# A change to a kernel

A Trainium2 kernel in raw Bass. Each change is traced through the code before it is run; then its result is given, and at the end why.

## The inputs

From the reference program:

~~~python
kernel_name = 'mk_adaln_d2_jaxref_r8_57b593'
~~~

The reference program's inputs, by name, type and shape:

~~~text
L0_attn_hidden_states: float32 [4, 256, 256]
L0_attn_W_qkvz: float32 [256, 12288]
L0_attn_W_ba: float32 [256, 64]
L0_attn_conv_w: float32 [8192, 4]
L0_attn_dt_bias: float32 [32]
L0_attn_A_log: float32 [32]
L0_attn_norm_weight: float32 [128]
L0_attn_W_out: float32 [4096, 256]
L0_ffn_wq_gate: int32 [704, 256]
L0_ffn_s_gate: float32 [704]
L0_ffn_wq_up: int32 [704, 256]
L0_ffn_s_up: float32 [704]
L0_ffn_wq_down: int32 [256, 704]
L0_ffn_s_down: float32 [256]
L0_c: float32 [4, 256]
L0_wmod: float32 [256, 1536]
L1_attn_wq: float32 [256, 256]
L1_attn_wk: float32 [256, 256]
L1_attn_wv: float32 [256, 256]
L1_attn_wo: float32 [256, 256]
L1_ffn_factors: float32 [8, 256, 256]
L1_ffn_bias: float32 [256]
L1_c: float32 [4, 256]
L1_wmod: float32 [256, 1536]
~~~

## The kernel

This version passes the check below. Parts that the changes do not touch are left out, as marked.

~~~python
import concourse.bass as bass
from concourse import mybir
from contextlib import ExitStack
import numpy as np
F32 = mybir.dt.float32
BF16 = mybir.dt.bfloat16
F32R = mybir.dt.float32r
I32 = mybir.dt.int32
ALU = mybir.AluOpType
ACT = mybir.ActivationFunctionType
AX = mybir.AxisListType
B, T, D = 4, 256, 256
P = 128
NC = T // P
# ... lines 15 to 32 left out
def build(nc, x_d, wqkvz_d, wba_d, convw_d, dtb_d, alog_d, nw_d, wout_d, wg_d, sg_d, wu_d, su_d, wd_d, sd_d,
# ... lines 34 to 36 left out
    def sem(name):
        if name not in sems:
            sems[name] = outer.enter_context(nc.semaphore(name))
        return sems[name]
    def wait(eng, name, value):
        if isinstance(value, int) and value <= 0:
            return
        eng.wait_ge(sem(name), value)
# ... lines 45 to 51 left out
    with outer:
        def sb(name, shape, dt=F32, ctx=outer):
            return ctx.enter_context(nc.sbuf_tensor(name, shape, dt))
        bank = [outer.enter_context(nc.psum_tensor(f"bank{i}", [P, 512], F32)) for i in range(8)]
# ... lines 56 to 73 left out
        ident = eye[:, 0:P]
# ... lines 75 to 80 left out
        def ln_norm(dve, i, b):
            dve.wait_ge(sem("ln_rstd"), 2 * (i * B + b + 1))
            for t in range(NC * b, NC * (b + 1)):
                nc.vector.tensor_scalar(xn[:, t, :], x[:, t, :], mv[:, t, 0:1], rstd[:, t:t + 1],
                                        ALU.subtract, ALU.mult).then_inc(sem("ln_norm"), 1)
# ... lines 86 to 92 left out
        def ln_power(pool, i, b):
            ts = slice(NC * b, NC * (b + 1))
            pool.wait_ge(sem("ln_mv"), i * NT + NC * (b + 1))
            nc.gpsimd.tensor_scalar(vare[:, ts], mv[:, ts, 1], 1e-5, None, ALU.add).then_inc(sem("ln_rstd"), 1)
# ... lines 97 to 101 left out
        def ln_turn(pe, i, b, banks=(0, 1)):
# ... lines 103 to 105 left out
            for k in range(KC):
                for c in range(NC):
                    last = nc.tensor.transpose(bank[banks[b % 2]][:, k * T + c * P:k * T + (c + 1) * P],
                                               xn[:, NC * b + c, k * P:(k + 1) * P], ident)
# ... lines 110 to 125 left out
        with ExitStack() as early:
            rvz = sb("rvz", [P, KC, 2 * R * DK], ctx=early)
            wvz0 = [sb(f"wvz_{half}0", [P, KC, 2 * R * DK], F32R, ctx=early) for half in ("hi", "lo")]
            sqk = [sb(f"sqk{i}", [P, 2, T], ctx=early) for i in range(2)]
# ... lines 130 to 134 left out
            hh, hl = (sb(name, [P, KC, B * T], F32R, ctx=early) for name in ("hh", "hl"))
        area_a, area_b = (sb(f"area_{c}", [P, 4608]) for c in "ab")
        area_c = sb("area_c", [P, B * 6 * R * P])
        area_d = sb("area_d", [P, 2 * KC * B * T])
        def part(area, lo, shape, dt=F32):
            n = 1
            for size in shape:
                n *= size
            a = area[:, lo:lo + n]
            a = a if dt == F32 else a.bitcast(dt)
            names = "abcd"[:len(shape)]
            if len(shape) > 1:
                a = a.rearrange(f"p ({' '.join(names)}) -> p {' '.join(names)}", **dict(zip(names[1:], shape[1:])))
            return a
        wT, dT = [part(area_a, i * 1536, [KC, HT * P]) for i in range(2)], part(area_a, 2 * 1536, [HT, D])
        wraw, draw = [part(area_b, i * 1536, [HT, D], I32) for i in range(2)], part(area_b, 2 * 1536, [KC, HID], I32)
        wnat, dnat = [part(area_b, i * 1536, [HT, D]) for i in range(2)], part(area_b, 2 * 1536, [KC, HID])
        gsil = part(area_b, 2 * 1536, [2, T])
        wn1, wT1, hT2 = (part(area_c, i * 2048, shape) for i, shape in enumerate(([4, KC, D], [4, KC, D], [KC, B * T])))
        gates = part(area_d, 0, [2, 2, B, D])
        def rows(m):
            return P if m < HT - 1 else HREM
        def residual(ch, t_out, b, branch, layer, m, mark):
            g = gates[:, layer, m, b, :].unsqueeze(1).broadcast_to([P, NC, D])
            nc.vector.wait_ge(sem(f"gate_in{layer}"), 32)
            wait(nc.vector, mark, b)
            ch.after(nc.vector.tensor_tensor(t_out, branch, g, ALU.mult))
            xv = x[:, NC * b:NC * (b + 1), :]
            nc.vector.tensor_tensor(xv, xv, t_out, ALU.add).then_inc(sem(mark), 1)
        acc = xn
        with ExitStack() as s1:
            wvz = [wvz0, [sb(f"wvz_{half}1", [P, KC, 2 * R * DK], F32R, ctx=s1) for half in ("hi", "lo")]]
            wo = [sb(f"wo{p}", [P, R, D], ctx=s1) for p in range(2)]
            alb = [alb0[:], x[:].rearrange("p t d -> p (t d)").rearrange("p (r n) -> p r n", r=R)]
            cw = [sb(f"cw{p}", [P, 4, TAPS], ctx=s1) for p in range(2)]
            bet = [sb(f"bet{p}", [P, NT, R], ctx=s1) for p in range(2)]
# ... lines 171 to 177 stand in the diff
            ss = [sb(f"ss{i}", [P, 4], ctx=s1) for i in range(2)]
            ro = [sb(f"ro{i}", [P, 4], ctx=s1) for i in range(2)]
            rcn = [sb(f"rcn{i}", [P, 2], ctx=s1) for i in range(2)]
            cj = [sb(f"cj{i}", [P, NC, R], ctx=s1) for i in range(2)]
            vsc = [sb(f"vsc{p}", [P, B, 4], ctx=s1) for p in range(2)]
            E1 = [sb(f"E1_{i}", [P, R, T], ctx=s1) for i in range(2)]
            E2 = [sb(f"E2_{i}", [P, R, P], ctx=s1) for i in range(2)]
            BP1 = sb("BP1", [P, RING - B, 6 * R, P], ctx=s1)
            def bp_of(kh, b):
                n = (kh * B + b + RING - 1) % RING
                return BP0[:, n] if n < B else BP1[:, n - B]
            DT = sb("DT", [2 * SLOTS, BLK, BLK], ctx=s1)
            Dm, Tt = DT[0:SLOTS], DT[SLOTS:2 * SLOTS]
            Tn = sb("Tn", [SLOTS, BLK, BLK], ctx=s1)
            tmp = sb("tmp", [SLOTS, 256], ctx=s1)
            U = sb("U", [P, B, NC * R, HALF], ctx=s1)
            UT = sb("UT", [P, B, NC * R, P], ctx=s1)
            A1 = sb("A1", [P, B * NC * R, BLK], ctx=s1)
            A2 = sb("A2", [P, 2 * NC * R, HALF], ctx=s1)
            zs = hT[:].rearrange("p k n -> p (k n)").rearrange("p (b c n) -> p b c n", b=B, c=NC)
            Vs = sb("Vs", [P, B, NC, R, DK], ctx=s1)
            R2 = sb("R2", [P, R, DK], ctx=s1)
            Y = sb("Y", [P, NC, R, DK], ctx=s1)
            og = sb("og", [P, NC, R, DK + 1], ctx=s1)
            ogn = sb("ogn", [P, NC, R, DK], ctx=s1)
            junk = sb("junk", [P, DK + 1], ctx=s1)
            OTs = sb("OTs", [P, R, NC, P], ctx=s1)
            wsc = sb("wsc", [P, 3, HT], ctx=s1)
            rt = sb("rt2", [P, NC, D], ctx=s1)
            hact = [part(area_b, b * 1536, [HT, T]) for b in range(2)]
            hact += [BP1[:].rearrange("p b z t -> p (b z t)")[:, b * 1536:(b + 1) * 1536].rearrange("p (m t) -> p m t", m=HT) for b in range(2)]
            craw = rt[0:B]
            csil = sb("csil", [P, 2, KC, B], ctx=s1)
            lent = ogn[:].rearrange("p c h d -> p (c h d)")
            wba = lent[:, 0:KC * 2 * NVH].rearrange("p (k n) -> p k n", k=KC)
            dtb, alog, ea = (lent[:, KC * 2 * NVH + i * NVH:KC * 2 * NVH + (i + 1) * NVH] for i in range(3))
            wmod = BP1[:, 0:B].rearrange("p b z t -> p (b z t)").rearrange("p (l k n) -> p l k n", l=2, k=KC)
            gx, gn, gu, gw, gl, gd = (Vs[:].rearrange("p b c h d -> p (b c h d)")[:, i * NT * NVH:(i + 1) * NT * NVH]
                                      .rearrange("p (t h) -> p t h", t=NT) for i in range(6))
            alpT = DT[SLOTS:SLOTS + NVH].rearrange("s j i -> s (j i)")
            gcol = modT[:].rearrange("p l n b -> p (l n b)").rearrange("p (g r) -> p g r", g=4)[:, :, 2 * KC * B:3 * KC * B]
            gabs = sb("gabs", [P, 4, KC * B], ctx=s1)
            gpos = sb("gpos", [P, 4, KC * B], ctx=s1)
            bQK, bG1, bG2, bV, bVT, bF, bX, bO = bank
            bZ, bOT, bU = bV, bVT, bO
            NTS = 2 + 2 * (BLK - 1)
            def at(kh, b, per, k=0):
                return kh * (B * per) + (b * per + k)
            LEAD_QK, LEAD_GRAM, LEAD_VZ = 2 * B + 1, 2 * B, 3
            NG = NKH * B
            def shift(kh, b, n):
                dk, bb = divmod(b + n, B)
                return kh + dk, bb
            def exists(kh, b, n):
                return not isinstance(kh, int) or 0 <= B * kh + b + n < NG
            PARTS = ((0, hh), (1, hh), (0, hl))
            def pe_qk(kh, p, b, t):
                if t == 0:
                    if b == 0:
                        wait(nc.tensor, "wqk_split", kh + 1)
                    wait(nc.tensor, "conv_qk", at(kh, b, 6))
                for k in range(KC):
                    for n, (w, h) in enumerate(PARTS):
                        last = nc.tensor.matmul(bQK[:, t * T:(t + 1) * T], wqk[p][w][:, k, t * DK:(t + 1) * DK],
                                                h[:, k, b * T:(b + 1) * T], start=(k + n == 0), stop=(k == KC - 1 and n == 2))
                if t == 1:
                    last.then_inc(sem("qk_mm"), 1)
            def pe_gram0(kh, p, b):
# ... lines 246 to 261 stand in the diff
                    if b == 0:
                        wait(nc.tensor, "wvz_split", kh + 1)
                    wait(nc.tensor, "conv_v", at(kh, b, 6))
                    wait(nc.tensor, "silu_z", at(kh, b, 1))
                for k in ks:
                    for n, (w, h) in enumerate(PARTS):
                        last = nc.tensor.matmul(bV[:, t * T:(t + 1) * T], wvz[p][w][:, k, t * DK:(t + 1) * DK],
                                                h[:, k, b * T:(b + 1) * T], start=(k + n == 0), stop=(k == KC - 1 and n == 2))
                if t == 1 and KC - 1 in ks:
                    last.then_inc(sem("v_mm"), 1)
            def pe_z(kh, p, b, c):
                if c == 0:
                    wait(nc.tensor, "conv_v", at(kh, b, 6, 6))
                for k in range(KC):
                    for n, (w, h) in enumerate(PARTS):
                        last = nc.tensor.matmul(bZ[:, c * 256:(c + 1) * 256], h[:, k, b * T + c * P:b * T + (c + 1) * P],
                                                wvz[p][w][:, k, R * DK:2 * R * DK], start=(k + n == 0), stop=(k == KC - 1 and n == 2))
                if c == 1:
                    last.then_inc(sem("z_mm"), 1)
            def pe_vt(kh, p, b, turned):
                wait(nc.tensor, "silu_v", at(kh, b, 1, 1))
                wait(nc.tensor, "vs", at(kh, b, 2))
                wait(nc.tensor, "ots", turned)
                for c in range(NC):
                    for h in range(R):
                        n = c * R + h
                        last = nc.tensor.transpose(bVT[:, n * P:(n + 1) * P], sv[b % 2][:, h, c * P:(c + 1) * P], ident)
                last.then_inc(sem("vt"), 1)
            HS = float(HD) ** -0.5
            def block_of(kh, b, h, x, c, i):
                if c == 0:
                    return bp_of(kh, b)[:, (0 if x else 4 * R) + 2 * h + i, :]
                return bp_of(kh, b)[:, 2 * R + 2 * h + 1 - x, :]
            U_MM, U_EV = 5, 8
            def slots(bs):
                return [(b, m, *divmod(m, R), b * NC * R + m) for b in bs for m in range(NC * R)]
            def pe_merge_diag(kh):
# ... lines 299 to 364 left out
            def pe_ot(kh, p, b, scaled):
                wait(nc.tensor, "ogn", at(kh, b, 4, 4))
                wait(nc.tensor, "vs", min(scaled, 2 * NG))
                for h in range(R):
                    for c in range(NC):
                        n = h * NC + c
                        last = nc.tensor.transpose(bOT[:, n * P:(n + 1) * P], ogn[:, c, h, :], ident)
# ... lines 372 to 386 left out
            def pe_turn_up(j, i, pair):
                bk = prep_bank(j)
# ... lines 389 to 391 left out
                for m in (2 * pair, 2 * pair + 1):
                    wait(nc.tensor, "deq", i * HT + m + 1)
                    for k in range(KC):
                        last = nc.tensor.transpose(bk[:, k * T + m % 2 * P:k * T + m % 2 * P + rows(m)],
                                                   wnat[i][0:rows(m), m, k * P:(k + 1) * P], ident[0:rows(m), 0:rows(m)])
                last.then_inc(sem("prep_mm"), 1)
            def pe_turn_down(j, pair):
                bk = prep_bank(j)
                wait(nc.tensor, "deq", 2 * HT + KC)
                for m in (2 * pair, 2 * pair + 1):
                    for k in range(KC):
                        last = nc.tensor.transpose(bk[0:rows(m), m % 2 * T + k * P:m % 2 * T + (k + 1) * P], dnat[:, k, m * P:m * P + rows(m)], ident)
                last.then_inc(sem("prep_mm"), 1)
            def pe_turn_w1(j, i):
                bk = prep_bank(j)
                wait(nc.tensor, "w1_in", 64)
                for k in range(KC):
                    for m in range(KC):
                        last = nc.tensor.transpose(bk[:, k * D + m * P:k * D + (m + 1) * P], wn1[:, i, m, k * P:(k + 1) * P], ident)
# ... lines 411 to 476 left out
            def pe_step(kh, p, b):
                qk, gram, vz, vt, last = (beside(kh, p, b, n) for n in (LEAD_QK, LEAD_GRAM, LEAD_VZ, LEAD_VZ - 1, -1))
                zl = late_z(kh, p, b)
                now = at(kh, b, 1)
                if gram:
                    pe_gram0(*gram)
                if last and merges(last[2]):
                    pe_o(*last, 1)
                if gram:
                    pe_gram1(*gram)
# ... lines 487 to 514 left out
                    pe_merge_64(kh, None, 1)
                    pe_solve(kh, p, b, 1)
                    if vt:
                        pe_vt(*vt, now)
                    pe_solve(kh, p, b, 2)
                    pe_o(kh, p, b, 0)
                else:
                    pe_solve(kh, p, b, 0)
                    pe_behind_solve(kh, b)
                    if zl:
                        pe_z(*zl, 0)
                        pe_z(*zl, 1)
                    if vt:
                        pe_vt(*vt, now - 1)
                    if qk:
                        pe_qk(*qk, 0)
                        pe_qk(*qk, 1)
                    pe_solve(kh, p, b, 1)
                    if vz:
                        pe_v(*vz, 0)
                        pe_v(*vz, 1)
                    pe_before_ot(kh, b)
                    pe_ot(*last, 2 * (now + 3))
                    pe_solve(kh, p, b, 2)
                    pe_o(kh, p, b, 0)
                    pe_f(*last, 0)
                    pe_o(kh, p, b, 1)
                    if kh == NKH - 1 and b == B - 1:
                        pe_turn_w1(12, 3)
                    pe_f(*last, 1)
            def act_tap0(kh, p, b, name, bk, dst, first):
                wait(nc.scalar, name + "_mm", at(kh, b, 1, 1))
                wait(nc.scalar, "silu_" + name, at(kh, b, 1))
                for t in range(2):
                    nc.scalar.activation(dst[:, 1 - t if name == "qk" else t, :], bk[:, t * T:(t + 1) * T], ACT.Copy,
                                         scale=cw[p][:, first + t, TAPS - 1:TAPS]).then_inc(sem("tap0_" + name), 1)
# ... lines 551 to 561 stand in the diff
                nc.scalar.activation(zs[:, b].rearrange("p c n -> p (c n)"), bZ[:], ACT.Silu).then_inc(sem("silu_z"), 1)
            def act_silu_v(kh, p, b):
                wait(nc.scalar, "conv_v", at(kh, b, 6, 6))
                wait(nc.scalar, "vt", at(kh, b, 1, -1))
                nc.scalar.activation(sv[b % 2][:], cv[:], ACT.Silu).then_inc(sem("silu_v"), 1)
            def act_vs(kh, p, b):
                wait(nc.scalar, "vt", at(kh, b, 1, 1))
                wait(nc.scalar, "vpow", kh + 1)
                for c in range(NC):
                    nc.scalar.activation(Vs[:, b, c], bVT[:, c * 256:(c + 1) * 256].rearrange("p (h d) -> p h d", h=R), ACT.Copy,
                                         scale=vsc[p][:, b, 2 + c:3 + c]).then_inc(sem("vs"), 1)
            def act_y(kh, p, b, c):
                n = 0 if c == 0 else 2
                wait(nc.scalar, "x_mm", at(kh, b, 3, n + 1))
                if c == 0:
                    wait(nc.scalar, "o", at(kh, b, 2))
                nc.scalar.activation(Y[:, c], bX[:, n % 2 * 256:n % 2 * 256 + 256].rearrange("p (h d) -> p h d", h=R),
                                     ACT.Copy).then_inc(sem("y"), 1)
            def act_merge_diag(kh):
                wait(nc.scalar, "u_mm", kh * U_MM + 1)
                nc.scalar.activation(A1[:].rearrange("p s n -> p (s n)"), bU[:], ACT.Copy, scale=-1.0).then_inc(sem("u_evac"), 1)
            def act_merge_32(kh):
                wait(nc.scalar, "u_mm", kh * U_MM + 2)
                for dst, r in ((U[32:64, :, :, 0:32], slice(32, 64)), (UT[64:96, :, :, 96:128], slice(64, 96)), (UT[0:32, :, :, 32:64], slice(0, 32))):
                    nc.scalar.activation(dst, bU[r, :].rearrange("p (b m n) -> p b m n", b=B, m=NC * R), ACT.Copy).then_inc(sem("u_evac"), 1)
            def act_merge_low(kh, g):
                wait(nc.scalar, "u_mm", kh * U_MM + 3 + g)
                nc.scalar.activation(A2[64:128].rearrange("p s n -> p (s n)"), bU[64:128, :], ACT.Copy, scale=-1.0).then_inc(sem("u_evac"), 1)
            def act_merge_high(kh, g):
                wait(nc.scalar, "u_mm", kh * U_MM + 4 + g)
                nc.scalar.activation(UT[0:64, 2 * g:2 * g + 2, :, 64:128], bU[0:64, :].rearrange("p (b m n) -> p b m n", b=2, m=NC * R),
                                     ACT.Copy).then_inc(sem("u_evac"), 1)
            def act_ss(kh, p, b):
                wait(nc.scalar, "ro", at(kh, b, 1, -1))
                for c in range(NC):
                    wait(nc.scalar, "og", at(kh, b, 2, c + 1))
                    for h in range(R):
                        n = c * R + h
                        wait(nc.scalar, "ss", at(kh, b, 4, n))
                        nc.scalar.activation(junk[:], og[:, c, h, :], ACT.Square, accum_out=ss[b % 2][:, n:n + 1]).then_inc(sem("ss"), 1)
# ... lines 602 to 717 left out
                        act_turned_w1(12, 3)
            def dve_tap(kh, p, b, name, bk, dst, first, s):
                for t in range(2):
                    if s == 1:
                        wait(nc.vector, "tap0_" + name, at(kh, b, 2, 2))
                    else:
                        wait(nc.vector, "conv_" + name, at(kh, b, 6, 2 * (s - 2) + t + 1))
                    d = dst[:, 1 - t if name == "qk" else t, s:T]
                    nc.vector.scalar_tensor_tensor(d, bk[:, t * T:(t + 1) * T - s], cw[p][:, first + t, TAPS - 1 - s:TAPS - s], d,
                                                   ALU.mult, ALU.add).then_inc(sem("conv_" + name), 1)
            def dve_scan(kh, p, b, n):
                if kh == 0:
                    wait(nc.vector, "alb_act", b + 1)
                elif b == 0 and n == 0:
                    wait(nc.vector, f"alb_in{p}", (kh - p) * 8 + 16 * p)
                h, i = n % R, b % 2
                wait(nc.vector, "bp", at(kh, b, 4, -4))
                if n < R:
                    nc.vector.tensor_tensor_scan(E1[i][:, h, :], alb[p][:, h, b * T:(b + 1) * T], eye[:], 0.0,
                                                 ALU.mult, ALU.add).then_inc(sem("scan"), 1)
                else:
                    nc.vector.tensor_tensor_scan(E2[i][:, h, :], alb[p][:, h, b * T + P:(b + 1) * T], ident, 0.0,
                                                 ALU.mult, ALU.add).then_inc(sem("scan"), 1)
            def dve_split_qk(kh, p):
                wait(nc.vector, "wqk_high", kh + 1)
                nc.vector.tensor_tensor(wqk[p][1][:], rqk[:], wqk[p][0][:].bitcast(F32), ALU.subtract).then_inc(sem("wqk_split"), 1)
            def dve_split_vz(kh, p):
                wait(nc.vector, "wvz_high", kh + 1)
                nc.vector.tensor_tensor(wvz[p][1][:], rvz[:], wvz[p][0][:].bitcast(F32), ALU.subtract).then_inc(sem("wvz_split"), 1)
            def splits(kh, p, b, split_qk, split_vz):
                if kh and exists(kh + 1, 0, 0):
                    split_vz(kh + 1, 1 - p)
                if exists(kh + 3, 0, 0):
                    split_qk(kh + 3, 1 - p)
            def dve_bet(kh, p):
                src = beta[:, :, kh * R:kh * R + R] if isinstance(kh, int) else beta[:, :, bass.ds(kh * R, R)]
# ... lines 754 to 768 stand in the diff
                    wait(nc.vector, "cj", at(kh, b, 1, 1))
                    wait(nc.vector, "scan", at(kh, b, 4, 4))
                for h in range(R):
                    if c == 0:
                        dst = bp_of(kh, b).rearrange("p (z n) t -> p z (n t)", z=3)[:, 0:3:2, 2 * h * P:2 * (h + 1) * P]
                        g, e = bG1[:].rearrange("p (x t) -> p x t", x=2), E1[i][:, h, :].unsqueeze(1).broadcast_to([P, 2, T])
                    else:
                        dst = bp_of(kh, b)[:, 2 * R + 2 * h:2 * R + 2 * (h + 1), :]
                        g, e = bG2[:, 0:2 * P].rearrange("p (x t) -> p x t", x=2), E2[i][:, h, :].unsqueeze(1).broadcast_to([P, 2, P])
                    nc.vector.scalar_tensor_tensor(dst, g, cj[i][:, c, h:h + 1], e, ALU.mult, ALU.mult).then_inc(sem("bp"), 1)
            def dve_r2(kh, p, b):
                wait(nc.vector, "x_mm", at(kh, b, 3, 2))
                nc.vector.tensor_tensor(R2[:], Vs[:, b, 1], bX[:, 256:512].rearrange("p (h d) -> p h d", h=R), ALU.subtract).then_inc(sem("r2"), 1)
            def dve_og(kh, p, b):
                for c in range(NC):
                    wait(nc.vector, "o", at(kh, b, 2, 2))
                    wait(nc.vector, "silu_z", at(kh, b, 1, 1))
                    if c == 0:
                        wait(nc.vector, "ogn", at(kh, b, 4))
                    nc.vector.scalar_tensor_tensor(og[:, c, :, 0:DK], bO[:, c * 256:(c + 1) * 256].rearrange("p (h d) -> p h d", h=R),
                                                   vsc[p][:, b, c:c + 1], zs[:, b, c, :].rearrange("p (h d) -> p h d", h=R), ALU.mult, ALU.mult).then_inc(sem("og"), 1)
            def dve_acc(kh, p, b):
                wait(nc.vector, "f", at(kh, b, 1, 1))
                a = acc[:, NC * b:NC * (b + 1), :].rearrange("p c d -> p (c d)")
                wait(nc.vector, "acc", at(kh, b, 1, 1 - B))
                nc.vector.tensor_tensor(a, a, bF[:], ALU.add).then_inc(sem("acc"), 1)
            def dve_step(kh, p, b):
                qk, gram, vz, last = (beside(kh, p, b, n) for n in (LEAD_QK, LEAD_GRAM, LEAD_VZ, -1))
                def taps_qk(n):
                    if qk:
                        dve_tap(*qk, "qk", bQK, cqk, 0, n)
                def taps_v(n):
                    if vz:
                        dve_tap(*vz, "v", bV, cv, 2, n)
                def scans(g, lo, hi):
                    for n in range(lo, hi):
                        dve_scan(*g, n)
                ahead = [beside(kh, p, b, LEAD_GRAM + n) for n in range(3)]
                def scans_ahead(n, lo=0, hi=2 * R):
                    if ahead[n]:
                        scans(ahead[n], lo, hi)
                if gram and gram[2] == 0:
                    dve_bet(gram[0], gram[1])
                if gram:
# ... lines 813 to 820 stand in the diff
                    dve_r2(kh, p, b)
                    if b == 2:
                        scans_ahead(1, R, 2 * R)
                for taps in (taps_v, taps_qk) if merges(b) else (taps_qk, taps_v):
                    for n in range(1, TAPS):
                        taps(n)
                if not merges(b):
                    dve_og(kh, p, b)
                if last:
                    dve_acc(*last)
                if merges(b):
                    scans_ahead(1)
                    dve_r2(kh, p, b)
                    scans_ahead(2)
                    splits(kh, p, b, dve_split_qk, dve_split_vz)
                    dve_og(kh, p, b)
            def dve_dequant(i, m):
                wait(nc.vector, "ffn_w_in", 160)
                if i < 2:
                    w, q, sc = wnat[i][0:rows(m), m, :], wraw[i][0:rows(m), m, :], wsc[0:rows(m), i, m:m + 1]
                else:
                    w, q, sc = dnat[:, m, :], draw[:, m, :], wsc[:, 2, m:m + 1]
                nc.vector.tensor_scalar(w, q, -128.0, sc, ALU.add, ALU.mult).then_inc(sem("deq"), 1)
            def dve_hact(b, m):
                n, r = HT * b + m, rows(m)
                wait(nc.vector, "up_mm", n + 1)
                wait(nc.vector, "gsil", n + 1)
                nc.vector.tensor_tensor(hact[b][0:r, m, :], gsil[0:r, n % 2, :], bank[2 + n % 2][0:r, 0:T], ALU.mult).then_inc(sem("hact"), 1)
            def dve_behind(kh, b, ch):
                if kh == NKH - 2 and b >= 2:
                    for m in range(HT):
                        dve_dequant(b - 2, m)
                if kh < NKH - 1:
                    return
                if b == 0:
                    for m in range(KC):
                        dve_dequant(2, m)
                if b >= 2:
                    ln_norm(nc.vector, 1, b - 2)
                if b >= 1:
                    nc.vector.wait_ge(sem(f"x_in{b - 1}"), 32)
                    nc.vector.wait_ge(sem("acc"), at(NKH - 1, b, 1))
                    residual(ch, rt[:], b - 1, acc[:, NC * (b - 1):NC * b, :], 0, 0, "res0a")
# ... lines 864 to 870 stand in the diff
                wait(nc.gpsimd, "ss", at(kh, b, 4, 4))
                wait(nc.gpsimd, "ogn", at(kh, b, 4, -4))
                nc.gpsimd.tensor_tensor(ro[b % 2][:], ss[b % 2][:], mhalf[:, 0:4], ALU.pow).then_inc(sem("ro"), 1)
            SPLIT = ((0, 14), (14, 18), (18, 25), (25, BLK - 1))
            def pool_step_done(ins, value):
                ins.then_inc(sem("t_step"), 1)
                wait(nc.gpsimd, "t_step", value)
            def pool_inverse_start(kh):
                wait(nc.gpsimd, "t_out0", kh * 32)
                wait(nc.gpsimd, "t_turned", 2 * kh)
                pool_step_done(nc.gpsimd.memset(Tn[:], 0.0), kh * NTS + 1)
                pool_step_done(nc.gpsimd.affine_select(out=Tn[:], in_=Tn[:], compare_op=ALU.not_equal, fill=1.0, base=0,
                                                       pattern=[[1, BLK], [-1, BLK]], channel_multiplier=0), kh * NTS + 2)
            def pool_inverse(kh, lo, hi):
                if lo == 0 and hi > 0:
                    wait(nc.gpsimd, "blk_in", (kh + 1) * 16)
                for j in range(lo, hi):
                    r, c = BLK - 1 - j, j + 1
                    t = tmp[:, 0:r * c].rearrange("p (i c) -> p i c", c=c)
                    pool_step_done(nc.gpsimd.tensor_tensor(t, Dm[:, j, j + 1:BLK].unsqueeze(2).broadcast_to([SLOTS, r, c]),
                                                           Tn[:, j, 0:c].unsqueeze(1).broadcast_to([SLOTS, r, c]), ALU.mult),
                                   kh * NTS + 2 * j + 3)
                    pool_step_done(nc.gpsimd.tensor_tensor(Tn[:, j + 1:BLK, 0:c], Tn[:, j + 1:BLK, 0:c], t, ALU.subtract),
                                   kh * NTS + 2 * j + 4)
            def pool_step(kh, p, b):
                if kh + 1 < NKH:
                    pool_inverse(kh + 1, *SPLIT[b])
                if b == B - 1 and kh + 2 < NKH:
                    pool_inverse_start(kh + 2)
                pool_ro(kh, p, b)
                if b == 0 and kh + 1 < NKH:
                    pool_vpow(kh + 1, 1 - p)
            def sp_load_qk(kh):
                p = kh % 2
                wait(nc.sync, "wqk_split", kh)
                wait(nc.sync, "conv_qk", at(kh - 1, 0, 6))
# ... lines 907 to 962 left out
            block = s1.enter_context(nc.Block())
            @block.sync
            def _(sp):
                for l, c_d in enumerate((c0_d, c1_d)):
# ... lines 967 to 1004 left out
                def load_ffn():
# ... lines 1006 to 1008 left out
                    for i, (w_d, s_d) in enumerate(((wg_d, sg_d), (wu_d, su_d))):
# ... lines 1010 to 1052 left out
                for i, w_d in enumerate((wq1_d, wk1_d, wv1_d, wo1_d)):
# ... lines 1054 to 1058 left out
            def _(pe):
                pe.wait_ge(sem("const"), 3)
                pe.wait_ge(sem("c_in"), 32)
                for l in range(2):
                    for k in range(KC):
                        n = l * KC + k
                        last = nc.tensor.transpose(bank[2][:, n * B:(n + 1) * B], craw[:, l, k * P:(k + 1) * P], ident[0:B, 0:B])
                last.then_inc(sem("c_tr"), 1)
                pe.wait_ge(sem("csil"), 1)
                def modulation(l, ms, bk=bF):
                    for m in ms:
                        for j in range(KC):
                            n = m * KC + j
                            for k in range(KC):
                                last = nc.tensor.matmul(bk[:, (l * MODS * KC + n) * B:(l * MODS * KC + n + 1) * B],
# ... lines 1074 to 1083 left out
                def spread_alpha(b):
                    wait(pe, "alb_act", b - 1)
                    for r in range(R):
                        for c in range(NC):
                            last = nc.tensor.matmul(bank[5 + b % 2][:, r * T + c * P:r * T + (c + 1) * P],
                                                    gx[:, NC * b + c, r:r + 1].broadcast_to([P, P]), ident, start=True, stop=True)
                    last.then_inc(sem("alb_mm"), 1)
                def turn_alpha(h):
                    for t in range(4 * h, 4 * (h + 1)):
                        last = nc.tensor.transpose(bank[4 - h][0:NVH, t % 4 * P:(t % 4 + 1) * P], gx[:, t, :], ident)
# ... lines 1094 to 1180 left out
            def _(act):
# ... lines 1182 to 1184 left out
                def place_mod(l, m, bk=bF):
                    src = bk[:, (l * MODS + m) * half:(l * MODS + m + 1) * half]
# ... lines 1187 to 1271 left out
                    if b == 1:
                        place_h(3)
                        act.wait_ge(sem("og"), 2 * NG)
                    ln_place(act, 2, b - 1, 1, 0, 1, (4, 5))
            @block.vector
            def _(dve):
                dve.wait_ge(sem("const"), 3)
                ln_vector(dve, 0, lambda b: dve.wait_ge(sem(f"x_in{b}"), 16))
                dve_split_qk(0, 0)
                for b in range(B):
                    dve.wait_ge(sem("hh"), b + 1)
                    bs = slice(b * T, (b + 1) * T)
                    nc.vector.tensor_tensor(hl[:, :, bs], hT[:, :, bs], hh[:, :, bs].bitcast(F32), ALU.subtract).then_inc(sem("hl"), 1)
                gc = Chain(dve, "g_chain")
                dve.wait_ge(sem("wba_in"), 48)
                dve.wait_ge(sem("ba_proj"), B)
                gc.after(nc.vector.tensor_tensor(gx.rearrange("p t (h r) -> p t h r", r=R), ba(1).rearrange("p (t h) r -> p t h r", t=NT),
                                                 dtb.rearrange("p (h r) -> p h r", r=R).unsqueeze(1).broadcast_to([P, NT, NKH, R]), ALU.add))
                nc.vector.scalar_tensor_tensor(gn, gx, -1.0, gx, ALU.mult, ALU.min).then_inc(sem("g_neg"), 1)
                dve.wait_ge(sem("g_act"), 2)
                nc.vector.tensor_scalar(gw, gu, 1.0, None, ALU.add).then_inc(sem("gw"), 1)
                dve.wait_ge(sem("gw"), 1)
                gc.after(nc.vector.tensor_scalar(gd, gw, -1.0, 1e-30, ALU.add, ALU.add))
                gc.after(nc.vector.reciprocal(gd, gd))
                dve.wait_ge(sem("g_act"), 3)
                gc.after(nc.vector.scalar_tensor_tensor(gl, gl, 1e-30, gd, ALU.add, ALU.mult))
                gc.after(nc.vector.tensor_tensor(gl, gl, gu, ALU.mult))
                gc.after(nc.vector.scalar_tensor_tensor(gl, gx, 0.0, gl, ALU.max, ALU.add))
                nc.vector.scalar_tensor_tensor(gu, gl, -1.0, ea.unsqueeze(1).broadcast_to([P, NT, NVH]), ALU.mult, ALU.mult)\
                    .then_inc(sem("g_log"), 1)
                def lead_taps(g):
                    for n in range(1, TAPS):
                        dve_tap(g // B, g // B % 2, g % B, "qk", bQK, cqk, 0, n)
                def lead_scans(g):
                    for n in range(2 * R):
                        dve_scan(g // B, g // B, g % B, n)
# ... lines 1308 to 1315 stand in the diff
                nc.vector.memset(bU[:], 0.0).then_inc(sem("u_zero"), 1)
                dve.wait_ge(sem("nw_in"), 16)
                nc.vector.tensor_scalar(nw[:], nw[:], float(DK) ** 0.5, None, ALU.mult).then_inc(sem("nw_scaled"), 1)
                lead_scans(0)
                dve.wait_ge(sem("const1"), 1)
                for g in range(1, B):
                    lead_taps(g)
                    lead_bp(g - 1)
                    lead_scans(g)
                lead_bp(B - 1)
                for g in range(B, LEAD_QK):
                    b = g - B
                    if b == 0:
                        dve_bet(1, 1)
                    if g == 2 * B:
                        dve_split_qk(2, 0)
                    lead_taps(g)
                    if b:
                        lead_bp(g - 1)
                    if g < LEAD_GRAM:
                        lead_scans(g)
                    if b < LEAD_VZ:
                        for n in range(1, TAPS):
                            dve_tap(0, 0, b, "v", bV, cv, 2, n)
                dve_split_vz(1, 1)
                ch = Chain(dve, "gate_chain")
                dve.wait_ge(sem("modT"), 2 * MODS)
                ch.after(nc.vector.scalar_tensor_tensor(gabs[:], gcol, -1.0, gcol, ALU.mult, ALU.max))
                ch.after(nc.vector.tensor_scalar(gabs[:], gabs[:], 0.25, None, ALU.max))
                ch.after(nc.vector.tensor_scalar(gpos[:], gcol, 0.0, 2.0, ALU.is_ge, ALU.mult))
                nc.vector.scalar_tensor_tensor(gcol, gpos[:], -1.0, gabs[:], ALU.add, ALU.mult).then_inc(sem("gates"), 1)
                dve.wait_ge(sem("acc0"), 1)
                steps(dve_step, 0, 0)
                chf = Chain(dve, "ffn_chain")
                for kh in range(1, NKH):
                    for b in range(B):
# ... lines 1352 to 1378 left out
                nc.vector.tensor_reduce(sel[:], split[:], AX.X, ALU.add).then_inc(sem("sel"), 1)
                dve.wait_ge(sem("sel"), 1)
            @block.gpsimd
            def _(pool):
# ... lines 1383 to 1388 left out
                for t, v in ((ones[:], 1.0), (npow[:, 0:2], -0.5), (npow[:, 2:4], 0.5),
# ... lines 1390 to 1419 left out
                for i, first in enumerate((0, HD)):
# ... lines 1421 to 1431 left out
        with ExitStack() as s3:
# ... lines 1433 to 1479 left out
            def _(pool):
# ... lines 1481 to 1491 left out
                def power_and_bias(b):
# ... lines 1493 to 1496 left out
                    nc.gpsimd.tensor_tensor(xv, xv, gbias[:, b, :].unsqueeze(1).broadcast_to([P, NC, D]), ALU.add).then_inc(sem("biased"), 1)
# ... lines 1498 to 1501 left out
                nc.gpsimd.tensor_tensor(fl, fac[:, 0], fac[:, 1], ALU.add).then_inc(sem("fsum"), 1)
                for r in range(2, RANK):
                    pool.wait_ge(sem("fsum"), n)
                    nc.gpsimd.tensor_tensor(fl, fl, fac[:, r], ALU.add).then_inc(sem("fsum"), 1)
# ... lines 1506 to 1508 left out
                nc.gpsimd.tensor_scalar(gscale[:], gates[:, 1, 1], float(RANK) ** -0.5, None, ALU.mult).then_inc(sem("mix_rows"), 1)
                nc.gpsimd.tensor_tensor(gbias[:], gates[:, 1, 1], biasb[:].unsqueeze(1).broadcast_to([P, B, D]), ALU.mult).then_inc(sem("mix_rows"), 1)
# ... lines 1511 to 1516 left out
            def _(dve):
                def q_copies(dst, src, m, cols):
                    for par in range(2):
                        last = nc.vector.tensor_scalar(dst[:, m, par, cols], src, sel[:, par:par + 1], None, ALU.mult)
# ... lines 1521 to 1526 left out
                def masked(n):
# ... lines 1528 to 1533 left out
                    for c, (lo, hi) in enumerate(((0, P), (P, 3 * P))):
                        nc.vector.tensor_tensor_reduce(prob[:, n % NBUF, lo:hi], bank[rg][:, lo:hi], amask[:, lo:hi], 1.0, 1e30,
                                                       ALU.add, ALU.min, mn[:, b, i, c:c + 1]).then_inc(sem("masked"), 1)
# ... lines 1537 to 1557 left out
                def divided(q):
# ... lines 1559 to 1563 left out
                    nc.vector.tensor_tensor(atT[:, m, :], bank[6 + m][:, 0:T], rTs[:], ALU.mult).then_inc(sem("attn"), 1)
# ... lines 1565 to 1569 left out
                def mixed(b):
# ... lines 1571 to 1573 left out
                    ch.after(nc.vector.tensor_tensor(rtf[:], bank[6][:].rearrange("p (c d) -> p c d", c=NC),
                                                     gscale[:, b, :].unsqueeze(1).broadcast_to([P, NC, D]), ALU.mult))
                    dve.wait_ge(sem("biased"), b + 1)
                    xv = x[:, NC * b:NC * (b + 1), :]
                    nc.vector.tensor_tensor(xv, xv, rtf[:], ALU.add).then_inc(sem("res1b"), 1)
# ... lines 1579 to 1603 left out
            def _(act):
# ... lines 1605 to 1614 left out
                def exponents(n):
                    b, i, m, par, rg, h = head(n)
                    for c, (lo, hi) in enumerate(((0, P), (P, 3 * P))):
# ... lines 1618 to 1638 left out
            def _(pe):
# ... lines 1640 to 1649 left out
                for m in range(KC):
                    for kind, bk in zip("qk", (4 + 2 * m, 5 - 2 * m)):
                        product(bank[bk][:, 0:T], kind, m, slice(0, T)).then_inc(sem("first_mm"), 1)
# ... lines 1653 to 1679 left out
                def turned(n):
                    pe.wait_ge(sem("expo"), 2 * (n + 1))
                    wait(pe, "pt", n - 1)
                    for j in range(3):
                        last = nc.tensor.transpose(bank[4 + n % 2][:, j * P:(j + 1) * P], prob[:, n % NBUF, j * P:(j + 1) * P], ident)
# ... lines 1685 to 1705 left out
                def spread(q):
                    b, m = divmod(q, 2)
                    pe.wait_ge(sem("rsum"), q + 1)
                    for c in range(NC):
                        last = nc.tensor.transpose(bank[6 + m][:, T + c * P:T + (c + 1) * P],
                                                   rsum[:, m, c, :], ident)
# ... lines 1712 to 1779 left out
~~~

## The check

Each version is built for the chip and then run in the instruction-level simulator with its race detector on. The run must end, and the outputs must be finite and agree with the reference within bounds. A version can fail by a data race, a semaphore race, a deadlock, NaN or inf, wrong values, a read of memory that it has not written, or a refusal by the build. The simulator fills memory that was never written with NaN and refuses most reads of bytes that still belong to an earlier tile.

## Change 1, to the kernel above

~~~diff
--- before.py
+++ after.py
@@ -171,7 +171,8 @@
             nw = sb("nw", [P, 1], ctx=s1)
             ones = sb("ones", [P, 1], ctx=s1)
             npow = sb("npow", [P, 4], ctx=s1)
-            sqq = sb("sqq", [P, 2, T], ctx=s1)
+            sqq = sb("sqq", [P, T], ctx=s1)
+            diag = sb("diag", [P, P], ctx=s1)
             cv = sb("cv", [P, R, T], ctx=s1)
             sv = [sb(f"sv{i}", [P, R, T], ctx=s1) for i in range(2)]
             nrm = [sb(f"nrm{p}", [P, B, 4], ctx=s1) for p in range(2)]
@@ -246,16 +247,15 @@
                 i = b % 2
                 wait(nc.tensor, "silu_qk", at(kh, b, 1, 1))
                 wait(nc.tensor, "bp", at(kh, b, 4))
-                nc.tensor.matmul(bG1[:], sqk[i][:, 0, 0:P], sqk[i][:].rearrange("p x t -> p (x t)"), start=True, stop=True)
+                nc.tensor.matmul(bG1[:], sqk[i][:, 0, 0:P], sqk[i][:].rearrange("p x t -> p (x t)"), start=True, stop=True)\
+                    .then_inc(sem("gram_k0"), 1)
             def pe_gram1(kh, p, b):
                 i = b % 2
                 nc.tensor.matmul(bG2[:, 0:2 * P].rearrange("p (x t) -> p x t", x=2), sqk[i][:, 0, P:T], sqk[i][:, :, P:T],
                                  start=True, stop=True)
-                wait(nc.tensor, "square_qk", at(kh, b, 1, 1))
-                for q in range(2):
-                    for c in range(NC):
-                        last = nc.tensor.matmul(bG2[:, 256 + 2 * q + c:257 + 2 * q + c], sqq[:, 1 - q, c * P:(c + 1) * P],
-                                                ones[:, 0:1], start=True, stop=True)
+                wait(nc.tensor, "square_q", at(kh, b, 1, 1))
+                for c in range(NC):
+                    last = nc.tensor.matmul(bG2[:, 256 + c:257 + c], sqq[:, c * P:(c + 1) * P], ones[:, 0:1], start=True, stop=True)
                 last.then_inc(sem("gram"), 1)
             def pe_v(kh, p, b, t, ks=range(KC)):
                 if t == 0:
@@ -551,11 +551,11 @@
             def act_silu_qk(kh, p, b):
                 wait(nc.scalar, "conv_qk", at(kh, b, 6, 6))
                 wait(nc.scalar, "gram", at(kh, b, 1, -1))
-                wait(nc.scalar, "square_qk", at(kh, b, 1))
+                wait(nc.scalar, "square_q", at(kh, b, 1))
                 nc.scalar.activation(sqk[b % 2][:], cqk[:], ACT.Silu).then_inc(sem("silu_qk"), 1)
                 wait(nc.scalar, "silu_qk", at(kh, b, 1, 1))
                 wait(nc.scalar, "gram", at(kh, b, 1))
-                nc.scalar.activation(sqq[:], sqk[b % 2][:], ACT.Square).then_inc(sem("square_qk"), 1)
+                nc.scalar.activation(sqq[:], sqk[b % 2][:, 1], ACT.Square).then_inc(sem("square_q"), 1)
             def act_silu_z(kh, p, b):
                 wait(nc.scalar, "z_mm", at(kh, b, 1, 1))
                 wait(nc.scalar, "og", at(kh, b, 2, -6))
@@ -754,15 +754,23 @@
                 nc.vector.tensor_copy(bet[p][:], src).then_inc(sem("bet"), 1)
             def dve_scales(kh, p, b):
                 i = b % 2
-                wait(nc.vector, "gram", at(kh, b, 1, 1))
+                wait(nc.vector, "gram_k0", at(kh, b, 1, 1))
                 wait(nc.vector, "vpow", kh - 1)
-                nc.vector.tensor_scalar(nrm[p][:, b], bG2[:, 256:260], 1e-6, None, ALU.add).then_inc(sem("nrm"), 1)
-                wait(nc.vector, "nrm", at(kh, b, 1, 1))
+                for c, bk in enumerate((bG1, bG2)):
+                    wait(nc.vector, "nrm_k", at(kh, b, 2, c))
+                    if c == 1:
+                        wait(nc.vector, "gram", at(kh, b, 1, 1))
+                    nc.vector.tensor_tensor_reduce(diag[:], bk[:, 0:P], ident, 1.0, 1e-6, ALU.mult, ALU.add,
+                                                   nrm[p][:, b, 2 + c:3 + c]).then_inc(sem("nrm_k"), 1)
+                wait(nc.vector, "nrm_k", at(kh, b, 2, 2))
                 nc.vector.reciprocal(rcn[i][:], nrm[p][:, b, 2:4]).then_inc(sem("rcn"), 1)
                 wait(nc.vector, "rcn", at(kh, b, 1, 1))
                 wait(nc.vector, "bet", kh + 1)
                 nc.vector.tensor_tensor(cj[i][:], bet[p][:, NC * b:NC * (b + 1), :], rcn[i][:].unsqueeze(2).broadcast_to([P, NC, R]),
                                         ALU.mult).then_inc(sem("cj"), 1)
+            def dve_nrm_q(kh, p, b):
+                wait(nc.vector, "gram", at(kh, b, 1, 1))
+                nc.vector.tensor_scalar(nrm[p][:, b, 0:2], bG2[:, 256:258], 1e-6, None, ALU.add).then_inc(sem("nrm_q"), 1)
             def dve_bp(kh, p, b, c):
                 i = b % 2
                 if c == 0:
@@ -813,8 +821,9 @@
                     if merges(b):
                         scans_ahead(0)
                     dve_scales(*gram)
-                    for c in range(NC):
-                        dve_bp(*gram, c)
+                    dve_bp(*gram, 0)
+                    dve_nrm_q(*gram)
+                    dve_bp(*gram, 1)
                 if not merges(b):
                     if b == 1:
                         scans_ahead(2, 0, R)
@@ -864,7 +873,8 @@
                     nc.vector.wait_ge(sem("res0a"), b)
                     ln_stats(nc.vector, 1, b - 1)
             def pool_vpow(kh, p):
-                wait(nc.gpsimd, "nrm", (kh + 1) * B)
+                wait(nc.gpsimd, "nrm_q", (kh + 1) * B)
+                wait(nc.gpsimd, "nrm_k", (kh + 1) * B * 2)
                 wait(nc.gpsimd, "og", (kh - 1) * B * 2)
                 nc.gpsimd.tensor_tensor(vsc[p][:], nrm[p][:], npow[:].unsqueeze(1).broadcast_to([P, B, 4]), ALU.pow).then_inc(sem("vpow"), 1)
             def pool_ro(kh, p, b):
@@ -1308,8 +1318,9 @@
                 def lead_bp(g):
                     kh, b = divmod(g, B)
                     dve_scales(kh, kh, b)
-                    for c in range(NC):
-                        dve_bp(kh, kh, b, c)
+                    dve_bp(kh, kh, b, 0)
+                    dve_nrm_q(kh, kh, b)
+                    dve_bp(kh, kh, b, 1)
                 lead_taps(0)
                 dve.wait_ge(sem("beta"), 1)
                 dve_bet(0, 0)
~~~

### Trace

1. The diff, hunk by hunk.
   - SBUF: `sqq` shrinks from [P, 2, T] to [P, T]; `diag` [P, P] is new.
   - `pe_gram0` now increments `gram_k0`. `pe_gram1` waits on `square_q` and makes two one-column products, at columns 256 and 257 of `bG2`, instead of four.
   - `act_silu_qk`: `square_qk` becomes `square_q`, and only `sqk[b % 2][:, 1]` is squared.
   - `dve_scales`: two `tensor_tensor_reduce` instructions read columns 0:P of `bG1` and `bG2` against `ident`, write `diag`, accumulate into `nrm[p][:, b, 2 + c]` and increment `nrm_k`. The new `dve_nrm_q` fills `nrm` columns 0:2 and increments `nrm_q`.
   - `dve_step` and `lead_bp`: the order is now bp 0, nrm_q, bp 1.
   - `pool_vpow`: the `nrm` wait becomes waits on `nrm_q` and `nrm_k`.

2. Space. `sqq` goes from 2048 to 1024 bytes per partition and `diag` adds 512, so the total falls by 512. No overflow comes from this change.

3. Do the diagonals hold the right norms? `act_tap0` and `dve_tap` write `dst[:, 1 - t ...]`, with weight column block t = 0 for q, so index 0 of `sqk` is k and index 1 is q.
   - `bG1` is `sqk[i][:, 0, 0:P]` transposed times [k | q]. Its columns 0:128 are k·k for tokens 0..127, and the diagonal is the squared norm of chunk 0.
   - `bG2[:, 0:2 * P]` uses `sqk[i][:, 0, P:T]` against `sqk[i][:, :, P:T]`. Its columns 0:128 are k·k of chunk 1.
   - The old code placed `sqq[:, 1 - q]` at `256 + 2 * q + c`, so q's norms stood at 256:258 and k's at 258:260, giving `nrm` 0:2 = q and 2:4 = k. The new code fills 2 + c with k and 0:2 with q. The layout is the same.

4. Is the reduction's argument order right? The printed use is `tensor_tensor_reduce(prob..., bank..., amask..., 1.0, 1e30, ALU.add, ALU.min, mn...)`. There 1.0 is a neutral scale and 1e30 the start value of a min. Here 1.0 is the scale, 1e-6 the start value of an add, and mult the first operation. The result is the diagonal plus 1e-6, which matches the old `1e-6` add. Off-diagonal products are finite times 0.

5. Operand legality. `bk[:, 0:P]` is the only PSUM tensor input and `ident` is in SBUF; the Trainium skill's PSUM page allows one PSUM tensor input to a VectorE instruction, and both outputs are fp32 in SBUF. `ident` is `eye[:, 0:P]`, and the vector block starts with `dve.wait_ge(sem("const"), 3)`. The line that fills `eye` is left out, but the PE transposes use the same bytes as an identity.

6. Reads of `bG1`. For g = 0, `gram_k0` ≥ 1 is met by the one product that fills all 512 columns. PE then goes on to `bG2`, or to `pe_o`, which `dve_og` shows to end in `bO`; these are not `bG1`. Can PE rewrite `bG1` for g = 1 under the diagonal read? `pe_gram0` waits `bp` ≥ 4, and every bp of g = 0 follows the `nrm_k` wait for 2. The read has finished by then.

7. Reads of `bG2`. At c = 1 DVE waits `gram` ≥ g + 1, whose increment sits on the last one-column product; matmuls complete in program order per the Trainium skill's TensorE page, so PE is out of the bank. Does anything hold the next `pe_gram1` until `dve_nrm_q` has read 256:258? No wait names `nrm_q` on PE, but PE needs `bp` ≥ 4(g + 1), and the last two of those increments come from `dve_bp(..., 1)`, issued after `dve_nrm_q`. The Trainium skill describes VectorE as strict FIFO, with a next op starting after the pipe drains unless no hold applies. The two bp instructions of c = 1 read the same bank `bG2` and are issued after `dve_nrm_q`, so its read precedes their completion in a single in-order datapath. Placing `dve_nrm_q` ahead of bp 1 is what makes the existing bp wait cover it.

8. Same-engine hazards on DVE. `diag` is written twice per group. `wait(nc.vector, "nrm_k", at(kh, b, 2, c))` gives 0 (skipped) and 1 for g = 0, then 2 and 3 for g = 1; at kh = 1, b = 3 it gives 14 and 15. Each write waits for the one before. The reciprocal waits at(kh, b, 2, 2) = 2 for g = 0 and 16 for g = 7, so both accumulator columns have landed. `rcn` and `cj` keep their waits.

9. `nrm` and Pool. `pool_vpow(0)` needs `nrm_q` ≥ 4 and `nrm_k` ≥ 8; one head has four groups, giving exactly 4 and 8. For kh = 1 the values are 8 and 16. Could a later head's increments satisfy these early? Only DVE increments them, in order, so reaching the count means all earlier ones. Overwriting `nrm[p]` at kh = 2 follows `wait(nc.vector, "vpow", kh - 1)` = 1, the read of kh = 0; `dve_nrm_q` comes later in the same queue.

10. ACT and `sqq`. For g = 1, the silu waits `square_q` ≥ 1 and the square waits `silu_qk` ≥ 2 and `gram` ≥ 1, so PE has finished with the old `sqq`. PE waits `square_q` ≥ 2 before reading. `sqq[:, c * P:(c + 1) * P]` is 128 columns by c = 0, 1: in bounds. Overwriting `sqk[0]` for g = 2 waits `gram` ≥ 1, which follows `gram_k0` of g = 0 on PE.

11. Deadlock? DVE formerly stopped at `gram` before everything in `dve_scales`; now it stops at `gram_k0` first and at `gram` one instruction later. `gram_k0` comes earlier on PE than `gram`. PE reaches `gram` through `square_q`, exactly where `square_qk` stood. `pe_o(*last, 1)` between the two gram calls was already there and was already ahead of `gram`. `dve_nrm_q`'s own `gram` wait is already met. Pool's two counts come no later than the group's bp 1, which waits on nothing new. No cycle is added.

12. Old names. `square_qk` and `nrm` lose their increments; the printed waits on them are all replaced. Uses in left-out lines, and the total of semaphores (two more than before), cannot be judged.

13. Weighing. The k norms, the epsilon, the columns and the counts agree on first, middle and last trips. The riskiest new access is `dve_nrm_q`'s read of `bG2[:, 256:258]`, closed by `wait(nc.tensor, "bp", at(kh, b, 4))` with bp 1 issued after it. The forecast is that the version passes.

Verdict before the run: it passes the check (chance of passing: 88 in 100).

### Result

The version passed the check. It also gave the right result on a Trainium2 chip.

## Why change 1 passed

A near version failed with a data race:

~~~text
PsumBankConflict: PSUM bank conflict (core 0): DVE READ(bank2) and the earlier PE WRITE(bank2) both use PSUM bank 2, partitions 0-31, and nothing orders them: the earlier instruction is PE instruction #80 and engine DVE is only synchronized with PE instructions through #78.
Prior Instruction I-1156 :  PE Matmult out=[dt.float32@bank2_set+257:[[512, 128], [1, 1]]] in=[dt.float32@ones_set:[[1, 128], [1, 1]], dt.float32@sqq_set+128:[[256, 128], [1, 128]]] start_tensor_calc=True stop_tensor_calc=True tile_size=(128, 128) tile_position=(0, 0)  update:S[gram]++1
[cut]
~~~

From that version to this one:

~~~diff
--- before.py
+++ after.py
@@ -248,10 +248,10 @@
                 wait(nc.tensor, "silu_qk", at(kh, b, 1, 1))
                 wait(nc.tensor, "bp", at(kh, b, 4))
-                nc.tensor.matmul(bG1[:], sqk[i][:, 0, 0:P], sqk[i][:].rearrange("p x t -> p (x t)"), start=True, stop=True)
+                nc.tensor.matmul(bG1[:], sqk[i][:, 0, 0:P], sqk[i][:].rearrange("p x t -> p (x t)"), start=True, stop=True)\
+                    .then_inc(sem("gram_k0"), 1)
             def pe_gram1(kh, p, b):
                 i = b % 2
-                last = nc.tensor.matmul(bG2[:, 0:2 * P].rearrange("p (x t) -> p x t", x=2), sqk[i][:, 0, P:T], sqk[i][:, :, P:T],
+                nc.tensor.matmul(bG2[:, 0:2 * P].rearrange("p (x t) -> p x t", x=2), sqk[i][:, 0, P:T], sqk[i][:, :, P:T],
                                  start=True, stop=True)
-                last.then_inc(sem("gram_kk"), 1)
                 wait(nc.tensor, "square_q", at(kh, b, 1, 1))
                 for c in range(NC):
@@ -755,8 +755,10 @@
             def dve_scales(kh, p, b):
                 i = b % 2
-                wait(nc.vector, "gram_kk", at(kh, b, 1, 1))
+                wait(nc.vector, "gram_k0", at(kh, b, 1, 1))
                 wait(nc.vector, "vpow", kh - 1)
                 for c, bk in enumerate((bG1, bG2)):
                     wait(nc.vector, "nrm_k", at(kh, b, 2, c))
+                    if c == 1:
+                        wait(nc.vector, "gram", at(kh, b, 1, 1))
                     nc.vector.tensor_tensor_reduce(diag[:], bk[:, 0:P], ident, 1.0, 1e-6, ALU.mult, ALU.add,
                                                    nrm[p][:, b, 2 + c:3 + c]).then_inc(sem("nrm_k"), 1)
~~~

The place that could most easily break is the k·k diagonal read of `bG2`, because PE also writes the one-column products at 256 and 257 of that bank. `if c == 1:` with `wait(nc.vector, "gram", at(kh, b, 1, 1))` holds the read until the last of them; `gram` sits on that product, and matmuls complete in program order. The `bG1` read needs only `gram_k0`.

The near version waited on `gram_kk`, the increment of the 256-column product, and then read `bG2` while the one-column products could still run. The message names PE's write at `bank2_set+257`, the product that carries `S[gram]++1`. It is PE #80, while DVE is synchronized only through #78, which fits `gram_kk` on the product two before it. The read is likely the diagonal one at c = 1, since the DVE instruction is cut.

The columns are disjoint, so the rule is by bank and quadrant, not by address. Message and Trainium skill (PSUM page) agree: a VectorE read and a TensorE write on one bank × quadrant collide, and the chip does not arbitrate.

The next group's rewrite is held by `wait(nc.tensor, "bp", at(kh, b, 4))`, with `dve_nrm_q` issued before bp 1. The near version on a chip: not run.

The trace in hindsight. The forecast was right. Step 7 decided it: `gram` ≥ g + 1 sits on the last one-column product, so PE is out of the bank before the c = 1 read. The counts in steps 8 and 9 recompute: 14, 15 and 16 for kh = 1, b = 3, and 4 and 8, then 8 and 16 for `pool_vpow`. Step 3 takes t = 0 as q although the load of `wqk` is left out; `cj` using `nrm` 2:4 supports it. Step 4 inferred the meaning of 1.0 and 1e-6 from the `amask` call. Steps 5 and 12 rested on the unprinted fill of `eye` and semaphore total. The pass, and the right result on the chip, settle these doubts.

To carry over. When a change lets VectorE read part of a PSUM bank earlier, check that the awaited semaphore covers TensorE's last write to that whole bank and quadrant that is not held behind the read, for instance by sitting on it or on a later product, even where the columns are disjoint.
